# Projection stage: layer norm apply moved from VectorE to ScalarE, and the output bias moved into the attention stage's output matmul

A Trainium2 kernel in raw Bass, reviewed for correctness before it was run.

## The reference

~~~python
import numpy as np
import jax
import jax.numpy as jnp
def _softmax(x, axis=-1):
    return jax.nn.softmax(x, axis=axis)
def _gelu(x):
    return jax.nn.gelu(x, approximate=True)
def _silu(x):
    return jax.nn.silu(x)
def _sigmoid(x):
    return jax.nn.sigmoid(x)
def _layernorm(x, axis=-1, eps=1e-05):
    m = jnp.mean(x, axis=axis, keepdims=True)
    v = jnp.var(x, axis=axis, keepdims=True)
    return (x - m) / jnp.sqrt(v + eps)
def _scatter_add(tgt, idx, src, axis=0):
    return tgt.at[idx].add(src)
def _segment_sum(src, seg, n):
    return jax.ops.segment_sum(src, seg, n)
kernel_name = 'mk_adj_ffn_d1_adj_r2_f63699'
def setup_inputs(seed: int=0):
    np.random.seed(seed)
    _w = jnp.asarray
    def _rec_inputs():
        import jax
        import jax.numpy as jnp
        _gk = jax.random.key(seed)
        x = -0.0005207 + 1.001 * jax.random.normal(jax.random.fold_in(_gk, 1), (16, 512, 128), jnp.float32)
        _w = (1.0 + jnp.arange(512, dtype=jnp.float32)) ** (-0.5)
        _w = _w / _w.mean()
        _pij = jnp.clip(0.015625 * _w[:, None] * _w[None, :], 0.0, 1.0)
        _a = jax.random.uniform(jax.random.fold_in(_gk, 2), (16, 512, 512)) < _pij
        _a = jnp.logical_or(_a, jnp.eye(512, dtype=bool))
        _af = _a.astype(jnp.float32)
        _af = _af * jax.random.uniform(jax.random.fold_in(_gk, 3), (16, 512, 512), jnp.float32, 0.05, 1)
        adj = _af
        return (x, adj)
    x, adj = _rec_inputs()
    def _L0_gnn_setup():
        import math
        import jax, jax.numpy as jnp
        import numpy as np
        HIDDEN = 128
        HEADS = 8
        HEAD_DIM = HIDDEN // HEADS
        key = jax.random.key(seed)
        ks = jax.random.split(key, 8)
        b, n = (2, 2048)
        node_state = jax.random.normal(ks[0], (b, n, HIDDEN), dtype=jnp.float32)
        adjacency = jax.random.uniform(ks[1], (b, n, n), dtype=jnp.float32)
        s = 1.0 / math.sqrt(HIDDEN)
        Wq = jax.random.uniform(ks[2], (HIDDEN, HIDDEN), jnp.float32, -s, s)
        Wk = jax.random.uniform(ks[3], (HIDDEN, HIDDEN), jnp.float32, -s, s)
        Wv = jax.random.uniform(ks[4], (HIDDEN, HIDDEN), jnp.float32, -s, s)
        Wo = jax.random.uniform(ks[5], (HIDDEN, HIDDEN), jnp.float32, -s, s)
        bo = jax.random.uniform(ks[6], (HIDDEN,), jnp.float32, -s, s)
        return {'node_state': node_state, 'adjacency': adjacency, 'Wq': Wq, 'Wk': Wk, 'Wv': Wv, 'Wo': Wo, 'bo': bo}
    _L0_gnn_all = _L0_gnn_setup()
    _L0_gnn_in = {k: v for k, v in _L0_gnn_all.items() if k in ('Wq', 'Wk', 'Wv', 'Wo', 'bo')}
    del _L0_gnn_all
    def _L0_ffn_setup():
        import jax, jax.numpy as jnp
        import numpy as np
        N_EXPERTS = 8
        TOP_K = 2
        key = jax.random.key(seed)
        ks = jax.random.split(key, 5)
        B, T, C, E, H = (8, 1024, 128, 8, 341)
        scale = 1.0 / np.sqrt(C)
        return {'x': jax.random.normal(ks[0], (B, T, C), dtype=jnp.float32), 'router_w': jax.random.normal(ks[1], (E, C), dtype=jnp.float32) * scale, 'w1': jax.random.normal(ks[2], (E, H, C), dtype=jnp.float32) * scale, 'w2': jax.random.normal(ks[3], (E, C, H), dtype=jnp.float32) * (1.0 / np.sqrt(H)), 'w3': jax.random.normal(ks[4], (E, H, C), dtype=jnp.float32) * scale}
    _L0_ffn_all = _L0_ffn_setup()
    _L0_ffn_in = {k: v for k, v in _L0_ffn_all.items() if k in ('router_w', 'w1', 'w2', 'w3')}
    del _L0_ffn_all
    return {'x': x, 'adj': adj, 'L0_gnn_Wq': _L0_gnn_in['Wq'], 'L0_gnn_Wk': _L0_gnn_in['Wk'], 'L0_gnn_Wv': _L0_gnn_in['Wv'], 'L0_gnn_Wo': _L0_gnn_in['Wo'], 'L0_gnn_bo': _L0_gnn_in['bo'], 'L0_ffn_router_w': _L0_ffn_in['router_w'], 'L0_ffn_w1': _L0_ffn_in['w1'], 'L0_ffn_w2': _L0_ffn_in['w2'], 'L0_ffn_w3': _L0_ffn_in['w3']}
def reference(x, adj, L0_gnn_Wq, L0_gnn_Wk, L0_gnn_Wv, L0_gnn_Wo, L0_gnn_bo, L0_ffn_router_w, L0_ffn_w1, L0_ffn_w2, L0_ffn_w3):
    import jax
    import jax.numpy as jnp
    def _L0_gnn_ref(node_state, adjacency, Wq, Wk, Wv, Wo, bo):
        import math
        import jax, jax.numpy as jnp
        import numpy as np
        HIDDEN = 128
        HEADS = 8
        HEAD_DIM = HIDDEN // HEADS
        b, n, _ = node_state.shape
        def split_heads(x):
            return x.reshape(b, n, HEADS, HEAD_DIM).transpose(0, 2, 1, 3)
        q = split_heads(node_state @ Wq.T)
        k = split_heads(node_state @ Wk.T)
        v = split_heads(node_state @ Wv.T)
        scores = jnp.einsum('bhqd,bhkd->bhqk', q, k) / math.sqrt(HEAD_DIM)
        log_adj = jnp.log(adjacency + 1e-06)
        scores = scores + log_adj[:, None, :, :]
        attn = jax.nn.softmax(scores, axis=-1)
        out = jnp.einsum('bhqk,bhkd->bhqd', attn, v)
        out = out.transpose(0, 2, 1, 3).reshape(b, n, HIDDEN)
        return out @ Wo.T + bo
    def _L0_ffn_ref(x, router_w, w1, w2, w3):
        import jax, jax.numpy as jnp
        import numpy as np
        N_EXPERTS = 8
        TOP_K = 2
        B, T, C = x.shape
        flat = x.reshape(-1, C)
        logits = flat @ router_w.T
        probs = jax.nn.softmax(logits, axis=-1)
        topk_probs, topk_idx = jax.lax.top_k(probs, TOP_K)
        topk_probs = topk_probs / (jnp.sum(topk_probs, axis=-1, keepdims=True) + 1e-09)
        onehot = jax.nn.one_hot(topk_idx, N_EXPERTS, dtype=flat.dtype)
        gates = jnp.einsum('nk,nke->ne', topk_probs, onehot)
        h1 = jnp.einsum('nc,ehc->neh', flat, w1)
        h3 = jnp.einsum('nc,ehc->neh', flat, w3)
        h = jax.nn.silu(h1) * h3
        y = jnp.einsum('neh,ech->nec', h, w2)
        out = jnp.einsum('ne,nec->nc', gates, y)
        return out.reshape(B, T, C)
    x = x + _L0_gnn_ref(_layernorm(x, axis=-1), adj, L0_gnn_Wq, L0_gnn_Wk, L0_gnn_Wv, L0_gnn_Wo, L0_gnn_bo)
    x = x + _L0_ffn_ref(_layernorm(x, axis=-1), L0_ffn_router_w, L0_ffn_w1, L0_ffn_w2, L0_ffn_w3)
    return x
_drawn_inputs = setup_inputs
def setup_inputs(seed=0):
    import zlib
    import numpy as np
    out = dict(_drawn_inputs(seed))
    spreads = {}
    factors = {}
    for name, (base, spread) in spreads.items():
        noise = np.random.default_rng([zlib.crc32(name.encode()), seed]).standard_normal(out[name].shape)
        drawn = base * np.exp(spread * noise) if base else spread * noise
        out[name] = jnp.asarray(drawn.astype(out[name].dtype))
    for name, factor in factors.items():
        out[name] = (out[name] * factor).astype(out[name].dtype)
    return out
~~~

## The kernel before

This version passed the check below.

Parts that the change does not touch are left out, as marked.

~~~python
import concourse.bass as bass
from concourse import mybir
from contextlib import ExitStack
F32 = mybir.dt.float32
BF16 = mybir.dt.bfloat16
F32R = mybir.dt.float32r
ALU = mybir.AluOpType
ACT = mybir.ActivationFunctionType
AX = mybir.AxisListType
P = 128
GRAPHS, NODES, HID = 16, 512, 128
HEADS = 8
DH = HID // HEADS
TILES = NODES // P
SLOTS = 16
HALF = SLOTS // 2
GROUP = HEADS // 2
Q_PARTS = (0, 0, 0, 1, 1, 2)
K_PARTS = (0, 1, 2, 0, 1, 0)
ROWS = len(Q_PARTS) * DH
QK_DMAS = 16 * 2 * len(Q_PARTS)
ADJ_EPS = 1e-6
LN_EPS = 1e-5
EXPERTS, TOP = 8, 2
FFN = 341
FT = -(-FFN // P)
TOKENS = GRAPHS * NODES
BLOCK = 256
SUB = BLOCK // P
REGION = TOKENS + BLOCK
N_BLOCKS = TOP * TOKENS // BLOCK + EXPERTS
TRASH = EXPERTS * REGION
DEEP = 4
EARLY = 2
FIRST, TOKEN = HID, HID + 1
WIDE = HID + 2
CONSTANTS = 9
POOL_SLOTS = (1, 3, 5, 7, 9, 11, 13, 15)
RING = 8
LAG = 4
EXPS = 2 * SLOTS
N_POOL = len(POOL_SLOTS)
N_DVE = SLOTS - N_POOL
# ... lines 44 to 56 left out
class Chain:
    def __init__(self, eng, sem, base):
        self.eng, self.sem, self.base, self.n = eng, sem, base, 0
    def link(self, ins, m=None):
        self.n += 1
        ins.then_inc(self.sem, 1)
        if m is None:
            self.eng.wait_ge(self.sem, self.base + self.n)
        else:
# ... lines 66 to 68 left out
def place(nc, ctx):
    m = Memory()
    def sb(name, shape, dt=F32):
        return ctx.enter_context(nc.sbuf_tensor(name, shape, dt))
    def sem(name):
        return ctx.enter_context(nc.semaphore(name))
    m.x = sb("x_all", [P, GRAPHS * TILES, HID])
    m.v = sb("v_all", [P, GRAPHS, TILES * HID])
    m.qs = sb("q_stack", [P, 4, GROUP, NODES], BF16)
    m.ks = sb("k_stack", [P, 4, GROUP, NODES], BF16)
    m.adj = sb("adj_T", [P, 2, TILES, NODES])
    m.qk_loaded = [sem(f"qk_loaded{g}") for g in range(4)]
    m.adj_loaded = [sem(f"adj_loaded{u}") for u in (0, 1)]
    m.vp = sb("v_pad", [P, 2, TILES, HEADS, 32])
    m.ones_ready, m.vp_ready = sem("ones_ready"), sem("v_pad_ready")
    m.ident = sb("ident", [P, P])
    m.wq, m.wk, m.wv, m.wo = (sb(n, [P, HID]) for n in ("wqT", "wkT", "wvT", "woT"))
    m.bo = sb("bo_rows", [P, HID])
    m.router = sb("routerT", [P, EXPERTS])
    m.before = sb("before_me", [P, P])
    m.ones = sb("all_ones", [P, P])
    m.small = sb("small_constants", [P, 2 * EXPERTS + TILES])
    m.blocks = sb("block_numbers", [P, N_BLOCKS])
    m.gates = sb("gates", [P, GRAPHS * TILES, TOP])
    m.counts = sb("seen_before", [P, TILES + 1, EXPERTS])
    m.psum = ctx.enter_context(nc.psum_tensor("psum", [P, 8, 512], F32))
    m.xr = sb("block_rows", [P, DEEP, SUB, WIDE])
    m.w13 = sb("w13_block", [P, DEEP, 2, FT, P])
    m.w2 = sb("w2_block", [P, DEEP, FT, HID])
    m.number = sb("expert_of_block_f", [P, N_BLOCKS])
    m.exp_i = sb("expert_of_block", [1, N_BLOCKS], mybir.dt.uint32)
    m.src_i = sb("read_row", [1, N_BLOCKS], mybir.dt.uint32)
    m.w13_loaded = [sem(f"w13_loaded{q}") for q in range(DEEP)]
    m.w2_loaded = [sem(f"w2_loaded{q}") for q in range(DEEP)]
    m.const_in = sem("const_in")
    m.ident_ready = sem("ident_ready")
    return m
# ... lines 106 to 112 left out
                         src[:, cols]).then_inc(m.qk_loaded[buf], 16)
def stage_projections(nc, m, x_d, w_d, qk_d, adj_d):
    with ExitStack() as ctx:
        def sb(name, shape, dt=F32):
            return ctx.enter_context(nc.sbuf_tensor(name, shape, dt))
        def sem(name):
            return ctx.enter_context(nc.semaphore(name))
        stats = sb("ln_stats", [P, 2, TILES, 6])
        mv = sb("ln_mean_var", [P, 2, TILES, 2])
        var_eps = sb("ln_var_eps", [P, 2, TILES])
        minus_half = sb("minus_half", [P, TILES])
        rstd = sb("ln_rstd", [P, 2, TILES])
        xn = sb("xn", [P, 2, TILES, HID])
        xnT = sb("xnT", [P, 2, NODES])
        parts = sb("qk_parts", [P, 2, 6, NODES], BF16)
        rest = sb("qk_rest", [P, 2, 2, NODES])
        x_in, x_landed = [sem("x_in0"), sem("x_in1")], sem("x_landed")
        half_ready, stats_ready, mv_ready = sem("half_ready"), sem("stats_ready"), sem("mv_ready")
        var_ready, rstd_ready = sem("var_ready"), sem("rstd_ready")
        xn_ready, xnT_psum, xnT_ready = sem("xn_ready"), sem("xnT_psum"), sem("xnT_ready")
        q_psum, k_psum, v_psum = sem("q_psum"), sem("k_psum"), sem("v_psum")
        high_ready, rest_ready, mid_ready = sem("high_ready"), sem("rest_ready"), sem("mid_ready")
        low_ready, v_ready, biased = sem("low_ready"), sem("v_ready"), sem("residual_biased")
        stored = [sem("stacks_stored0"), sem("stacks_stored1")]
        AHEAD = 3
        def every_graph(body):
            def walk(eng):
                with eng.Fori(0, GRAPHS // 2 - 3) as n:
                    for u in (0, 1):
                        body(2 * n + u, n, u)
                for b in range(GRAPHS - 6, GRAPHS):
                    body(b, b // 2, b % 2)
            return walk
        def exists(b):
            return not isinstance(b, int) or b < GRAPHS
        with nc.Block() as block:
            @block.sync
            def _(sp):
                def load(b, u):
                    sp.dma_start(m.x[:, bass.ds(b * TILES, TILES), :],
                                 x_d[b, :, :].rearrange("(t p) c -> p t c", p=P)).then_inc(x_in[u], 16)
                def landed(n, u):
# ... lines 155 to 158 left out
                for t, d in ((m.wq, w_d[0]), (m.wk, w_d[1]), (m.wv, w_d[2]), (m.wo, w_d[3]),
                             (m.bo, w_d[4]), (m.router, w_d[5]), (m.before, w_d[6]),
                             (m.small, w_d[7]), (m.blocks, w_d[8])):
                    sp.dma_start(t[:, :], d).then_inc(m.const_in, 16)
                for b in range(AHEAD):
                    landed(b // 2, b % 2)
                    load(b + 2, b % 2)
                def body(b, n, u):
                    if exists(b + AHEAD):
                        landed(n + (u + AHEAD) // 2, (u + AHEAD) % 2)
                    if exists(b + AHEAD + 2):
                        load(b + AHEAD + 2, (u + AHEAD) % 2)
                    sp.wait_ge(low_ready, 2 * b + 2 + 4)
                    sp.dma_start(qk_d[b, :, :, :].rearrange("s p c -> p s c"),
                                 parts[:, u, :, :]).then_inc(stored[u], 16)
# ... lines 174 to 179 left out
                for u in (0, 1):
                    sp.wait_ge(stored[u], 16 * (GRAPHS // 2) + 16)
            @block.gpsimd
            def _(pool):
                pool.memset(m.ident[:, :], 0.0).then_inc(m.ident_ready, 1)
                pool.wait_ge(m.ident_ready, 1)
                pool.affine_select(out=m.ident[:, :], in_=m.ident[:, :], compare_op=ALU.not_equal,
                                   fill=1.0, base=0, pattern=[[-1, P]], channel_multiplier=1
                                   ).then_inc(m.ident_ready, 1)
                pool.memset(m.ones[:, :], 1.0).then_inc(half_ready, 1)
                pool.memset(m.counts[:, :, :], 0.0).then_inc(half_ready, 1)
                pool.memset(minus_half[:, :], -0.5).then_inc(half_ready, 1)
                pool.wait_ge(half_ready, 3)
                pool.sem_inc(m.ones_ready, 1)
                def invert(b, u):
                    pool.wait_ge(var_ready, b + 1)
                    pool.tensor_tensor(rstd[:, u, :], var_eps[:, u, :], minus_half[:, :],
                                       ALU.pow).then_inc(rstd_ready, 1)
                def body(b, n, u):
                    for j in range(2):
                        pool.wait_ge(mid_ready, 2 * b + j + 1)
                        pool.tensor_tensor(parts[:, u, 3 * j + 2, :], rest[:, u, j, :],
                                           parts[:, u, 3 * j + 1, :], ALU.subtract).then_inc(low_ready, 1)
                    xb = m.x[:, bass.ds(b * TILES, TILES), :]
                    pool.tensor_tensor(xb, xb, m.bo[:, :].unsqueeze(1).to_broadcast([P, TILES, HID]),
                                       ALU.add).then_inc(biased, 1)
                    if exists(b + AHEAD):
                        invert(b + AHEAD, (u + AHEAD) % 2)
                for b in range(AHEAD):
                    invert(b, b % 2)
                pool.wait_ge(m.const_in, CONSTANTS * 16)
                every_graph(body)(pool)
                pool.wait_ge(biased, GRAPHS)
            @block.vector
            def _(dve):
                def statistics(b, u, k):
                    if k == 0:
                        wait_alone(dve, m, x_landed, b + 1)
                        for t in range(TILES):
                            last = dve.bn_stats(stats[:, u, t, :], m.x[:, b * TILES + t, :])
                        last.then_inc(stats_ready, 1)
                    if k == 1:
                        wait_alone(dve, m, stats_ready, b + 1)
                        for t in range(TILES):
                            last = dve.bn_aggr(mv[:, u, t, :], stats[:, u, t, :])
                        last.then_inc(mv_ready, 1)
                    if k == 2:
                        dve.wait_ge(mv_ready, b + 1)
                        dve.tensor_scalar_add(var_eps[:, u, :], mv[:, u, :, 1], LN_EPS
                                              ).then_inc(var_ready, 1)
                def norm(b, u):
                    dve.wait_ge(rstd_ready, b + 1)
                    wait_pos(dve, xnT_psum, b - 1)
                    for t in range(TILES):
                        last = dve.tensor_scalar(xn[:, u, t, :], m.x[:, b * TILES + t, :],
                                                 mv[:, u, t, 0:1], rstd[:, u, t:t + 1],
                                                 ALU.subtract, ALU.mult)
                    last.then_inc(xn_ready, 1)
                def split_rest(b, u, j):
                    dve.wait_ge(high_ready, 2 * b + j + 1)
                    dve.wait_ge(low_ready, 2 * b + j + 1)
                    dve.tensor_tensor(rest[:, u, j, :], m.psum[:, 2 + 2 * j + u, :],
                                      parts[:, u, 3 * j, :], ALU.subtract).then_inc(rest_ready, 1)
                def split_mid(b, u, j):
                    dve.wait_ge(rest_ready, 2 * b + j + 1 + 4)
                    dve.tensor_copy(parts[:, u, 3 * j + 1, :], rest[:, u, j, :]).then_inc(mid_ready, 1)
                dve.memset(m.vp[:, :, :, :, :], 0.0).then_inc(m.vp_ready, 1)
                dve.wait_ge(m.vp_ready, 1)
                dve.memset(m.vp[:, :, :, :, DH:DH + 1], 1.0).then_inc(m.vp_ready, 1)
                dve.sem_inc(low_ready, 4)
                dve.sem_inc(rest_ready, 4)
                for b in range(AHEAD):
                    for k in range(3):
                        statistics(b, b % 2, k)
                    if b < AHEAD - 1:
                        norm(b, b % 2)
                def body(b, n, u):
                    far, v = exists(b + AHEAD), (u + AHEAD) % 2
                    split_rest(b, u, 0)
                    if far:
                        statistics(b + AHEAD, v, 0)
                    split_mid(b, u, 0)
                    split_rest(b, u, 1)
                    if far:
                        statistics(b + AHEAD, v, 1)
                    split_mid(b, u, 1)
                    if far:
                        statistics(b + AHEAD, v, 2)
                    if exists(b + AHEAD - 1):
                        norm(b + AHEAD - 1, u)
                every_graph(body)(dve)
            @block.tensor
            def _(pe):
                pe.wait_ge(m.ident_ready, 2)
                pe.wait_ge(m.const_in, CONSTANTS * 16)
                def turn(b, u):
                    pe.wait_ge(xn_ready, b + 1)
                    for t in range(TILES):
                        last = pe.transpose(m.psum[:, u, t * P:(t + 1) * P], xn[:, u, t, :], m.ident[:, :])
                    last.then_inc(xnT_psum, 1)
                def body(b, n, u):
                    pe.wait_ge(xnT_ready, b + 1)
# ... lines 282 to 285 left out
                    pe.matmul(m.psum[:, 4 + u, :], m.wk[:, :], xnT[:, u, :],
                              start=True, stop=True).then_inc(k_psum, 1)
                    if exists(b + 1):
                        turn(b + 1, 1 - u)
                    pe.wait_ge(v_ready, b + 1)
                    for t in range(TILES):
                        last = pe.matmul(m.psum[:, 6 + u, t * P:(t + 1) * P],
                                         xnT[:, u, t * P:(t + 1) * P], m.wv[:, :], start=True, stop=True)
                    last.then_inc(v_psum, 1)
                turn(0, 0)
                every_graph(body)(pe)
            @block.scalar
            def _(act):
                act.sem_inc(v_ready, 2)
                act.sem_inc(stored[0], 16)
                act.sem_inc(stored[1], 16)
                def turned(b, u):
                    act.wait_ge(xnT_psum, b + 1)
                    wait_pos(act, v_psum, b - 1)
                    act.copy(xnT[:, u, :], m.psum[:, u, :]).then_inc(xnT_ready, 1)
                def body(b, n, u):
                    act.wait_ge(stored[u], 16 * n + 16)
                    act.wait_ge(q_psum, b + 1)
                    act.copy(parts[:, u, 0, :], m.psum[:, 2 + u, :]).then_inc(high_ready, 1)
                    act.wait_ge(k_psum, b + 1)
                    act.copy(parts[:, u, 3, :], m.psum[:, 4 + u, :]).then_inc(high_ready, 1)
                    if exists(b + 1):
                        turned(b + 1, 1 - u)
                    act.wait_ge(v_psum, b + 1)
                    act.copy(m.v[:, b, :], m.psum[:, 6 + u, :]).then_inc(v_ready, 1)
                act.wait_ge(m.ones_ready, 1)
                act.copy(m.ks[ROWS:ROWS + 3, :, :, :].rearrange("p g h c -> p (g h c)"),
                         m.ones[ROWS:ROWS + 3, 0:1].to_broadcast([3, 4 * GROUP * NODES])
                         ).then_inc(m.ones_ready, 1)
                turned(0, 0)
                every_graph(body)(act)
def expert(sp, m, j):
    return sp.value_load(m.exp_i[0:1, bass.ds(j, 1)], min_val=0, max_val=EXPERTS - 1)
def w13_in(sp, m, w13_d, e, q):
    sp.dma_start(m.w13[:, q, :, :, :].rearrange("p a t h -> p (a t h)"),
                 w13_d[bass.ds(e, 1), :, :].squeeze(0)).then_inc(m.w13_loaded[q], 16)
def w2_in(sp, m, w2_d, e, q):
    sp.dma_start(m.w2[:, q, :, :].rearrange("p t c -> p (t c)"),
                 w2_d[bass.ds(e, 1), :, :].squeeze(0)).then_inc(m.w2_loaded[q], 16)
class Tables:
    def __init__(self, nc, ctx, m, rows_d, w13_d, w2_d):
        def sb(name, shape, dt=F32):
            return ctx.enter_context(nc.sbuf_tensor(name, shape, dt))
# ... lines 334 to 348 left out
        self.e_ready, self.cnt_psum, self.chain, self.ends_ready, self.tab_ready, self.ends = (
            ctx.enter_context(nc.semaphore(n)) for n in (
                "empty_rows_ready", "counts_summed", "table_chain", "ends_ready", "table_ready",
                "region_ends_emptied"))
    def empty_rows(self, pool):
# ... lines 354 to 356 left out
        pool.tensor_scalar(empty[:, :, TOKEN], m.small[:, 2 * EXPERTS:2 * EXPERTS + SUB],
                           float(TOKENS), 1.0, ALU.add, ALU.mult).then_inc(self.e_ready, 1)
    def tensor(self, pe):
        pe.matmul(self.m.psum[:, 2, 0:EXPERTS], self.m.ones[:, :], self.m.counts[:, TILES, :],
                  start=True, stop=True).then_inc(self.cnt_psum, 1)
    def vector(self, dve):
# ... lines 363 to 367 left out
        L = Chain(dve, self.chain, 0).link
# ... lines 369 to 411 left out
def stage_attention(nc, m, adj_d, qk_d, rows_d, w13_d, w2_d):
    with ExitStack() as ctx:
        def sb(name, shape, dt=F32):
            return ctx.enter_context(nc.sbuf_tensor(name, shape, dt))
        def sem(name):
            return ctx.enter_context(nc.semaphore(name))
# ... lines 418 to 470 left out
        ST = [m.psum[:, 0, :], m.psum[:, 1, :]]
        SM = [m.psum[:, 2:4, :], m.psum[:, 4:6, :]]
        OT = m.psum[:, 6, :]
        MISC = m.psum[:, 7, :]
        CHOICE_AT = ((2, 0), (2, 1), (3, 0), (4, 0), (4, 1), (5, 0),
                     (6, 0), (6, 1), (7, 0), (8, 0), (8, 1), (9, 0))
        CHOICE = len(CHOICE_AT)
        STATS_AT = ((9, 0), (10, 0), (10, 1))
        PICK_AT = ((10, 0), (10, 1), (11, 0), (12, 0))
        RANKS = MISC[:, P:P + TILES * EXPERTS]
# ... lines 481 to 497 left out
        with nc.Block() as block:
# ... lines 499 to 534 left out
            def _(pool):
# ... lines 536 to 538 left out
                def product(b, n, u, s):
# ... lines 540 to 542 left out
                    pool.tensor_tensor(ex[:, s % RING, :, :], ex[:, s % RING, :, :],
                                       adj[:, u, s % HALF // 2, :].unsqueeze(1).to_broadcast([P, 2, NODES]),
                                       ALU.mult).then_inc(made_pool, 1)
                def scatter(c, cu, i):
                    if i == 0:
                        wait_alone(pool, m, pos_ready, c + 1)
                    t, k = i // TOP, i % TOP
                    pool.indirect_dma_start(
                        rows_d[:, :], bass.IndirectOffsetOnAxis(ap=pos2[:, cu, t, k:k + 1], axis=0),
                        xn[:, cu, t, :], None).then_inc(scattered[cu], 16)
                def body(b, n, u, scores, maxima, tail, route, rows):
                    v, nv = 1 - u, n + u
                    for s in range(SLOTS):
# ... lines 556 to 559 left out
                        if maxima and s == 8:
                            wait_alone(pool, m, adj_loaded[v], 16 * nv + 16)
                            pool.tensor_scalar(adj[:, v, :, :], adj[:, v, :, :], ADJ_EPS, 1.0,
                                               ALU.add, ALU.mult).then_inc(adj_ready, 1)
                        if tail and s == 11:
                            pool.wait_ge(var_ready, b)
# ... lines 566 to 568 left out
                for u in (0, 1):
                    pool.wait_ge(scattered[u], 16 * TILES * TOP * GRAPHS // 2)
            @block.scalar
            def _(act):
# ... lines 573 to 576 left out
                def max_high(b, g):
                    act.wait_ge(mt_psum, 2 * b + g + 1)
                    act.copy(mx_parts[:, g, 0, :], MISC[0:16, 0:P]).then_inc(mt_high, 1)
                def norm(c, cn, cu):
                    wait_alone(act, m, scattered[cu], 16 * TILES * TOP * cn)
                    wait_alone(act, m, shift_ready, c + 1)
                    for t in range(TILES):
                        last = act.activation(xn[:, cu, t, 0:HID], m.x[:, c * TILES + t, :], ACT.Identity,
                                              bias=minus_mean[:, t:t + 1], scale=rstd[:, t:t + 1])
                    last.then_inc(xn_ready, 1)
                def place_v(b, u):
                    wait_pos(act, pv_done, HALF * (b - 1))
# ... lines 589 to 591 left out
                def body(b, n, u, scores, maxima, tail, route, rows):
                    for s in range(SLOTS):
# ... lines 594 to 600 left out
                        if s == 0 and route:
                            act.wait_ge(xnT_psum, b - 1)
                            wait_pos(act, lg_psum, b - 2)
                            act.copy(xnT[:, :], MISC).then_inc(xnT_ready, 1)
                        if s == 3 and tail:
                            values_copy(b - 1, 1)
# ... lines 607 to 613 left out
                        if s == 7 and tail:
                            act.wait_ge(at_psum, b)
                            wait_pos(act, wo_psum, b - 1)
                            act.copy(anT[:, :], MISC).then_inc(at_ready, 1)
                        if s == 9 and tail:
                            act.wait_ge(wo_psum, b)
                            act.copy(m.x[:, bass.ds((b - 1) * TILES, TILES), :],
                                     MISC.rearrange("p (t c) -> p t c", t=TILES)).then_inc(x1_ready, 1)
                        if s == 13 and tail:
                            norm(b - 1, n - (1 - u), 1 - u)
# ... lines 624 to 629 left out
            def _(dve):
# ... lines 631 to 633 left out
                def low_parts(b, g, k):
                    i = 2 * b + g
                    if k == 0:
                        dve.wait_ge(mt_high, i + 1)
                        dve.tensor_tensor(mx_rest[:, g, :], MISC[0:16, 0:P], mx_parts[:, g, 0, :],
                                          ALU.subtract).then_inc(mt_rest, 1)
                    if k == 1:
                        dve.wait_ge(mt_rest, i + 1)
                        dve.tensor_copy(mx_parts[:, g, 1, :], mx_rest[:, g, :]).then_inc(mt_mid, 1)
                    if k == 2:
                        dve.wait_ge(mt_mid, i + 1)
                        dve.tensor_tensor(mx_parts[:, g, 2, :], mx_rest[:, g, :], mx_parts[:, g, 1, :],
                                          ALU.subtract).then_inc(mt_low, 1)
                def normalise(b, g, k):
                    i = 2 * b + g
# ... lines 649 to 652 left out
                    if k == 1:
# ... lines 654 to 657 left out
                        dve.tensor_tensor(out, t[:, :, :, 0:DH],
                                          rec[:, :, :].unsqueeze(3).to_broadcast([P, TILES, GROUP, DH]),
                                          ALU.mult).then_inc(an_ready, 1)
                def norm_stats(c, k):
                    if k == 0:
# ... lines 663 to 671 left out
                    if k == 2:
                        dve.wait_ge(mv_ready, c + 1)
                        dve.tensor_scalar_add(var_eps[:, :], mv[:, :, 1], LN_EPS).then_inc(var_ready, 1)
                def norm_shift(c):
                    dve.wait_ge(rstd_ready, c + 1)
                    dve.scalar_tensor_tensor(minus_mean[:, :], mv[:, :, 0], -1.0, rstd[:, :],
                                             ALU.mult, ALU.mult).then_inc(shift_ready, 1)
                lg = MISC[:, 0:TILES * EXPERTS].rearrange("p (t e) -> p t e", e=EXPERTS)
                def shift_logits(c, k):
# ... lines 681 to 684 left out
                    if k == 1:
                        dve.wait_ge(lmax_ready, c + 1)
                        dve.tensor_tensor(prob[:, :, :], lg,
                                          lmax[:, :].unsqueeze(2).to_broadcast([P, TILES, EXPERTS]),
                                          ALU.add).then_inc(lg_read, 1)
                def choose(c, cu, k):
                    if k == 0:
# ... lines 692 to 734 left out
                def pick_rows(c, cu, k):
                    if k == 0:
                        dve.wait_ge(rank_psum, c + 1)
                        dve.tensor_tensor(rank[:, :, :], RANKS.rearrange("p (t e) -> p t e", e=EXPERTS),
                                          m.small[:, EXPERTS:2 * EXPERTS].unsqueeze(1).to_broadcast(
                                              [P, TILES, EXPERTS]), ALU.add).then_inc(rank_read, 1)
                    if k == 1:
                        dve.wait_ge(rank_read, c + 1)
# ... lines 743 to 753 left out
                def body(b, n, u, scores, maxima, tail, route, rows):
                    for s in range(SLOTS):
                        for half in (0, 1):
# ... lines 757 to 762 left out
                            if half == 1 and scores and s not in POOL_SLOTS:
# ... lines 764 to 766 left out
                                dve.tensor_tensor(ex[:, s % RING, :, :], ex[:, s % RING, :, :],
                                                  adj[:, u, s % HALF // 2, :].unsqueeze(1).to_broadcast(
                                                      [P, 2, NODES]), ALU.mult).then_inc(made_dve, 1)
                            if route and s == 0:
                                shift_logits(b - 2, half)
# ... lines 772 to 787 left out
                every_window(body)(dve)
                dve.wait_ge(pos_ready, GRAPHS)
                tables.vector(dve)
            @block.tensor
            def _(pe):
                def body(b, n, u, scores, maxima, tail, route, rows):
# ... lines 794 to 809 left out
                    def turn_max(bb, g, buf):
                        pe.wait_ge(max_done, SLOTS * bb + HALF * g + HALF)
                        pe.transpose(MISC[0:16, 0:P], mx[:, buf, :], m.ident[:, :]).then_inc(mt_psum, 1)
                    def turn_values(bb, g):
                        pe.wait_ge(osb_ready, 2 * bb + g + 1)
# ... lines 815 to 818 left out
                    for s in range(SLOTS):
# ... lines 820 to 862 left out
                                pe.wait_ge(lg_read, b - 1)
                            turn_values(b - 1, 1)
                        if s == 7 and tail:
                            pe.wait_ge(an_ready, 2 * b)
                            for t in range(TILES):
                                last = pe.transpose(MISC[:, t * P:(t + 1) * P], an[:, t, :], m.ident[:, :])
                            last.then_inc(at_psum, 1)
                        if s == 9 and tail:
                            pe.wait_ge(at_ready, b)
                            pe.matmul(MISC, m.ident[:, :],
                                      m.x[:, bass.ds((b - 1) * TILES, TILES), :].rearrange(
                                          "p t c -> p (t c)"), start=True, stop=False)
                            for t in range(TILES):
                                last = pe.matmul(MISC[:, t * P:(t + 1) * P], anT[:, t * P:(t + 1) * P],
                                                 m.wo[:, :], start=False, stop=(t == TILES - 1))
                            last.then_inc(wo_psum, 1)
                        if s == 11 and tail:
                            wait_pos(pe, x1_ready, b)
                        if s == 11 and route:
                            pe.wait_ge(chosen, CHOICE * (b - 1))
                            pe.matmul(RANKS, m.before[:, :], given[:, :, :].rearrange("p t e -> p (t e)"),
                                      start=True, stop=False)
                            pe.matmul(RANKS, m.ones[:, :],
                                      m.counts[:, 0:TILES, :].rearrange("p t e -> p (t e)"),
                                      start=False, stop=True).then_inc(rank_psum, 1)
                        if s == 11 and maxima:
                            turn_max(b + 1, 0, 2 * v)
# ... lines 890 to 895 left out
                        if s == 15 and tail:
                            if scores:
                                pe.wait_ge(an_ready, 2 * b + 1)
                            elif route:
                                pe.wait_ge(rank_read, b - 1)
                            pe.wait_ge(xn_ready, b)
                            for t in range(TILES):
                                last = pe.transpose(MISC[:, t * P:(t + 1) * P], xn[:, 1 - u, t, 0:HID],
                                                    m.ident[:, :])
                            last.then_inc(xnT_psum, 1)
                every_window(body)(pe)
                pe.wait_ge(chosen, CHOICE * GRAPHS)
                tables.tensor(pe)
def stage_experts(nc, m, w13_d, w2_d, rows_d, outs_d):
    with ExitStack() as ctx:
        def sb(name, shape, dt=F32):
            return ctx.enter_context(nc.sbuf_tensor(name, shape, dt))
        def sem(name):
            return ctx.enter_context(nc.semaphore(name))
        NB = N_BLOCKS
# ... lines 916 to 933 left out
        H = [m.psum[:, 0:FT, :], m.psum[:, FT:2 * FT, :]]
        XT, Y = m.psum[:, 6, :], m.psum[:, 7, :]
# ... lines 936 to 952 left out
        with nc.Block() as block:
            @block.gpsimd
            def _(pool):
                def step(j, r, q):
# ... lines 957 to 962 left out
                    for t in range(SUB):
                        pool.indirect_dma_start(
                            outs_d[:, :], bass.IndirectOffsetOnAxis(ap=dest[:, q, t:t + 1], axis=0),
                            yr[:, q, t, :], None).then_inc(y_out[q], 16)
                every_block(step)(pool)
                for q in range(DEEP):
                    pool.wait_ge(y_out[q], 16 * SUB * (NB // DEEP))
            @block.vector
            def _(dve):
                dve.sem_inc(hid_ready, 2)
                dve.sem_inc(act_ready, 2)
                def split_weights(j, r, q):
# ... lines 975 to 979 left out
                    dve.wait_ge(w_high, j + 1)
                    dve.tensor_tensor(low, whole, high.bitcast(F32), ALU.subtract).then_inc(w_split, 1)
                def split_rows(j, q):
                    dve.wait_ge(xT_ready, j + 1)
# ... lines 984 to 988 left out
                def step(j, r, q):
# ... lines 990 to 996 left out
                    dve.tensor_scalar(second[:, q, :], xr[:, q, :, FIRST], m.number[:, bass.ds(j, 1)],
                                      float(TOKENS), ALU.not_equal, ALU.mult).then_inc(off_ready, 1)
                    dve.wait_ge(off_ready, j + 1)
                    if q % 2:
# ... lines 1001 to 1005 left out
                        dve.tensor_tensor(dest[:, q, :], second[:, q, :], odd_empty[:, q, :],
                                          ALU.add).then_inc(dest_ready, 1)
                    else:
                        dve.tensor_tensor(dest[:, q, :], second[:, q, :], xr[:, q, :, TOKEN],
                                          ALU.add).then_inc(dest_ready, 1)
                    if not is_int(j, NB - 1):
                        split_rows(nxt[0], nxt[2])
                    dve.wait_ge(act_ready, j + 1 + 2)
                    wait_pos(dve, y_psum, j - 1)
                    dve.tensor_tensor(hid[:, q % 2, :, :], act1[:, q % 2, :, :],
                                      H[q % 2][:, :, BLOCK:2 * BLOCK], ALU.mult).then_inc(hid_ready, 1)
                split_weights(0, 0, 0)
                split_rows(0, 0)
# ... lines 1019 to 1100 left out
def stage_combine(nc, m, outs_d, out_d):
    with ExitStack() as ctx:
        def sb(name, shape, dt=F32):
            return ctx.enter_context(nc.sbuf_tensor(name, shape, dt))
        def sem(name):
            return ctx.enter_context(nc.semaphore(name))
# ... lines 1107 to 1117 left out
        with nc.Block() as block:
            @block.sync
            def _(sp):
# ... lines 1121 to 1138 left out
                for q in range(DEEP):
                    sp.wait_ge(stored[q], 16 * (GRAPHS // DEEP))
            @block.scalar
            def _(act):
# ... lines 1143 to 1169 left out
def build(nc, x, adjT, wq, wk, wv, wo, bo, router, before, small, blocks, w13, w2, out):
    with ExitStack() as ctx:
        m = place(nc, ctx)
        qk = nc.dram_tensor("qk_parts_dram", [GRAPHS, 6, P, NODES], BF16).ap()
        rows = nc.dram_tensor("rows_by_expert", [TRASH + BLOCK, WIDE], F32).ap()
        outs = nc.dram_tensor("outs_by_choice", [TOP * TOKENS + 2 * BLOCK, HID], F32).ap()
        stage_projections(nc, m, x, (wq, wk, wv, wo, bo, router, before, small, blocks), qk, adjT)
        stage_attention(nc, m, adjT, qk, rows, w13, w2)
        stage_experts(nc, m, w13, w2, rows, outs)
        stage_combine(nc, m, outs, out)
def layout(x, adj, Wq, Wk, Wv, Wo, bo, router_w, w1, w2, w3):
    import numpy as np
    c = np.ascontiguousarray
    by_place = np.arange(HID).reshape(HEADS, DH).T.reshape(-1)
    w13 = np.zeros((EXPERTS, HID, 2, FT * P), np.float32)
    w13[:, :, 0, :FFN] = w1.transpose(0, 2, 1)
    w13[:, :, 1, :FFN] = w3.transpose(0, 2, 1)
    w2p = np.zeros((EXPERTS, FT * P, HID), np.float32)
    w2p[:, :FFN, :] = w2.transpose(0, 2, 1)
    small = np.zeros((P, 2 * EXPERTS + TILES), np.float32)
    small[:, :EXPERTS] = np.arange(EXPERTS)
    small[:, EXPERTS:2 * EXPERTS] = np.arange(EXPERTS) * REGION
    small[:, 2 * EXPERTS:] = np.arange(NODES).reshape(TILES, P).T
    return {
        "x": c(x), "adjT": c(adj.transpose(0, 2, 1)),
        "wq": c(Wq[by_place].T), "wk": c(Wk[by_place].T), "wv": c(Wv.T), "wo": c(Wo.T),
        "bo": c(np.broadcast_to(bo, (P, HID))), "router": c(router_w.T),
        "before": np.triu(np.ones((P, P), np.float32), 1),
        "small": small,
        "blocks": c(np.broadcast_to(np.arange(N_BLOCKS, dtype=np.float32), (P, N_BLOCKS))),
        "w13": w13.reshape(EXPERTS, HID, 2 * FT * P),
        "w2": c(w2p.reshape(EXPERTS, FT, P, HID).transpose(0, 2, 1, 3)).reshape(EXPERTS, P, FT * HID),
    }
def kernel(x, adj, L0_gnn_Wq, L0_gnn_Wk, L0_gnn_Wv, L0_gnn_Wo, L0_gnn_bo, L0_ffn_router_w,
           L0_ffn_w1, L0_ffn_w2, L0_ffn_w3):
    import numpy as np
    import concourse.bacc as bacc
    from concourse.bass_utils import run_bass_kernel_spmd
    given = (x, adj, L0_gnn_Wq, L0_gnn_Wk, L0_gnn_Wv, L0_gnn_Wo, L0_gnn_bo, L0_ffn_router_w,
             L0_ffn_w1, L0_ffn_w2, L0_ffn_w3)
    arrays = layout(*(np.asarray(a) for a in given))
    nc = bacc.Bacc("TRN2", target_bir_lowering=False, num_devices=1)
    args = {k: nc.dram_tensor(k, a.shape, mybir.dt.from_np(a.dtype), kind="ExternalInput").ap()
            for k, a in arrays.items()}
    out = nc.dram_tensor("out", (GRAPHS, NODES, HID), F32, kind="ExternalOutput").ap()
# ... lines 1215 to 1218 left out
~~~

## The change

The change takes load off VectorE and GpSimd in the projection stage. VectorE now computes only the small per-row shift −mean·rstd, and ScalarE applies the layer norm as one `Identity` activation per tile with per-partition bias and scale. The output bias no longer costs a GpSimd pass over `m.x`: it becomes a one-row matmul of `m.ones[0:1, :]` against a tiled bias, accumulated in the same PSUM group as the residual and the output projection.

~~~diff
--- before.py
+++ after.py
@@ -82,9 +82,9 @@
     m.vp = sb("v_pad", [P, 2, TILES, HEADS, 32])
     m.ones_ready, m.vp_ready = sem("ones_ready"), sem("v_pad_ready")
     m.ident = sb("ident", [P, P])
     m.wq, m.wk, m.wv, m.wo = (sb(n, [P, HID]) for n in ("wqT", "wkT", "wvT", "woT"))
-    m.bo = sb("bo_rows", [P, HID])
+    m.bo = sb("bo_of_tiles", [1, TILES * HID])
     m.router = sb("routerT", [P, EXPERTS])
     m.before = sb("before_me", [P, P])
     m.ones = sb("all_ones", [P, P])
     m.small = sb("small_constants", [P, 2 * EXPERTS + TILES])
@@ -121,8 +121,9 @@
         mv = sb("ln_mean_var", [P, 2, TILES, 2])
         var_eps = sb("ln_var_eps", [P, 2, TILES])
         minus_half = sb("minus_half", [P, TILES])
         rstd = sb("ln_rstd", [P, 2, TILES])
+        minus_mean = sb("ln_minus_mean_rstd", [P, 2, TILES])
         xn = sb("xn", [P, 2, TILES, HID])
         xnT = sb("xnT", [P, 2, NODES])
         parts = sb("qk_parts", [P, 2, 6, NODES], BF16)
         rest = sb("qk_rest", [P, 2, 2, NODES])
@@ -131,9 +132,9 @@
         var_ready, rstd_ready = sem("var_ready"), sem("rstd_ready")
         xn_ready, xnT_psum, xnT_ready = sem("xn_ready"), sem("xnT_psum"), sem("xnT_ready")
         q_psum, k_psum, v_psum = sem("q_psum"), sem("k_psum"), sem("v_psum")
         high_ready, rest_ready, mid_ready = sem("high_ready"), sem("rest_ready"), sem("mid_ready")
-        low_ready, v_ready, biased = sem("low_ready"), sem("v_ready"), sem("residual_biased")
+        low_ready, v_ready, shift_ready = sem("low_ready"), sem("v_ready"), sem("shift_ready")
         stored = [sem("stacks_stored0"), sem("stacks_stored1")]
         AHEAD = 3
         def every_graph(body):
             def walk(eng):
@@ -199,18 +200,13 @@
                     for j in range(2):
                         pool.wait_ge(mid_ready, 2 * b + j + 1)
                         pool.tensor_tensor(parts[:, u, 3 * j + 2, :], rest[:, u, j, :],
                                            parts[:, u, 3 * j + 1, :], ALU.subtract).then_inc(low_ready, 1)
-                    xb = m.x[:, bass.ds(b * TILES, TILES), :]
-                    pool.tensor_tensor(xb, xb, m.bo[:, :].unsqueeze(1).to_broadcast([P, TILES, HID]),
-                                       ALU.add).then_inc(biased, 1)
                     if exists(b + AHEAD):
                         invert(b + AHEAD, (u + AHEAD) % 2)
                 for b in range(AHEAD):
                     invert(b, b % 2)
-                pool.wait_ge(m.const_in, CONSTANTS * 16)
                 every_graph(body)(pool)
-                pool.wait_ge(biased, GRAPHS)
             @block.vector
             def _(dve):
                 def statistics(b, u, k):
                     if k == 0:
@@ -226,16 +222,12 @@
                     if k == 2:
                         dve.wait_ge(mv_ready, b + 1)
                         dve.tensor_scalar_add(var_eps[:, u, :], mv[:, u, :, 1], LN_EPS
                                               ).then_inc(var_ready, 1)
-                def norm(b, u):
+                def norm_shift(b, u):
                     dve.wait_ge(rstd_ready, b + 1)
-                    wait_pos(dve, xnT_psum, b - 1)
-                    for t in range(TILES):
-                        last = dve.tensor_scalar(xn[:, u, t, :], m.x[:, b * TILES + t, :],
-                                                 mv[:, u, t, 0:1], rstd[:, u, t:t + 1],
-                                                 ALU.subtract, ALU.mult)
-                    last.then_inc(xn_ready, 1)
+                    dve.scalar_tensor_tensor(minus_mean[:, u, :], mv[:, u, :, 0], -1.0, rstd[:, u, :],
+                                             ALU.mult, ALU.mult).then_inc(shift_ready, 1)
                 def split_rest(b, u, j):
                     dve.wait_ge(high_ready, 2 * b + j + 1)
                     dve.wait_ge(low_ready, 2 * b + j + 1)
                     dve.tensor_tensor(rest[:, u, j, :], m.psum[:, 2 + 2 * j + u, :],
@@ -251,9 +243,9 @@
                 for b in range(AHEAD):
                     for k in range(3):
                         statistics(b, b % 2, k)
                     if b < AHEAD - 1:
-                        norm(b, b % 2)
+                        norm_shift(b, b % 2)
                 def body(b, n, u):
                     far, v = exists(b + AHEAD), (u + AHEAD) % 2
                     split_rest(b, u, 0)
                     if far:
@@ -265,9 +257,9 @@
                     split_mid(b, u, 1)
                     if far:
                         statistics(b + AHEAD, v, 2)
                     if exists(b + AHEAD - 1):
-                        norm(b + AHEAD - 1, u)
+                        norm_shift(b + AHEAD - 1, u)
                 every_graph(body)(dve)
             @block.tensor
             def _(pe):
                 pe.wait_ge(m.ident_ready, 2)
@@ -298,8 +290,14 @@
             def _(act):
                 act.sem_inc(v_ready, 2)
                 act.sem_inc(stored[0], 16)
                 act.sem_inc(stored[1], 16)
+                def norm(b, u):
+                    wait_alone(act, m, shift_ready, b + 1)
+                    for t in range(TILES):
+                        last = act.activation(xn[:, u, t, :], m.x[:, b * TILES + t, :], ACT.Identity,
+                                              bias=minus_mean[:, u, t:t + 1], scale=rstd[:, u, t:t + 1])
+                    last.then_inc(xn_ready, 1)
                 def turned(b, u):
                     act.wait_ge(xnT_psum, b + 1)
                     wait_pos(act, v_psum, b - 1)
                     act.copy(xnT[:, u, :], m.psum[:, u, :]).then_inc(xnT_ready, 1)
@@ -312,12 +310,16 @@
                     if exists(b + 1):
                         turned(b + 1, 1 - u)
                     act.wait_ge(v_psum, b + 1)
                     act.copy(m.v[:, b, :], m.psum[:, 6 + u, :]).then_inc(v_ready, 1)
+                    if exists(b + AHEAD - 1):
+                        norm(b + AHEAD - 1, u)
                 act.wait_ge(m.ones_ready, 1)
                 act.copy(m.ks[ROWS:ROWS + 3, :, :, :].rearrange("p g h c -> p (g h c)"),
                          m.ones[ROWS:ROWS + 3, 0:1].to_broadcast([3, 4 * GROUP * NODES])
                          ).then_inc(m.ones_ready, 1)
+                norm(0, 0)
+                norm(1, 1)
                 turned(0, 0)
                 every_graph(body)(act)
 def expert(sp, m, j):
     return sp.value_load(m.exp_i[0:1, bass.ds(j, 1)], min_val=0, max_val=EXPERTS - 1)
@@ -871,8 +873,9 @@
                             pe.wait_ge(at_ready, b)
                             pe.matmul(MISC, m.ident[:, :],
                                       m.x[:, bass.ds((b - 1) * TILES, TILES), :].rearrange(
                                           "p t c -> p (t c)"), start=True, stop=False)
+                            pe.matmul(MISC, m.ones[0:1, :], m.bo[:, :], start=False, stop=False)
                             for t in range(TILES):
                                 last = pe.matmul(MISC[:, t * P:(t + 1) * P], anT[:, t * P:(t + 1) * P],
                                                  m.wo[:, :], start=False, stop=(t == TILES - 1))
                             last.then_inc(wo_psum, 1)
@@ -1192,9 +1195,9 @@
     small[:, 2 * EXPERTS:] = np.arange(NODES).reshape(TILES, P).T
     return {
         "x": c(x), "adjT": c(adj.transpose(0, 2, 1)),
         "wq": c(Wq[by_place].T), "wk": c(Wk[by_place].T), "wv": c(Wv.T), "wo": c(Wo.T),
-        "bo": c(np.broadcast_to(bo, (P, HID))), "router": c(router_w.T),
+        "bo": np.tile(bo, TILES)[None], "router": c(router_w.T),
         "before": np.triu(np.ones((P, P), np.float32), 1),
         "small": small,
         "blocks": c(np.broadcast_to(np.arange(N_BLOCKS, dtype=np.float32), (P, N_BLOCKS))),
         "w13": w13.reshape(EXPERTS, HID, 2 * FT * P),
~~~

## The check

The check is the build for the chip, then a run in the instruction-level simulator with its race detector on. The run must end, and the outputs must be finite and agree with the reference within bounds. The ways it can end:

A. it passes
B. a data race: two accesses to the same memory (SBUF, PSUM or DRAM) that nothing orders, a PSUM bank conflict among them
C. a semaphore race: a wait that different increments can meet, or an increment or clear that is not ordered with a wait and can change what the wait sees
D. deadlock or hang: instructions wait on each other for ever, whether the build finds the cycle, the simulator stops, or the run times out
E. NaN or inf turns up in an output or on the way
F. wrong values: finite, but they differ from the reference by more than the check allows
G. a read of memory that was never written or still holds another tile's data, or an access out of bounds
H. the build refuses the kernel: no space, an operand or instruction that the hardware rules do not allow, or a check of the builder such as low-precision accumulation
I. the chip stops the program with an error

## The review, before the run

**rstd, the slot under most suspicion.** `rstd` is `[P, 2, TILES]`. GpSimd writes slot b % 2 in `invert`. The readers are now VectorE (`norm_shift`) and ScalarE (`norm`, `scale=rstd[:, u, t:t + 1]`). `invert` waits only on `pool.wait_ge(var_ready, b + 1)`, which VectorE raises. In the old version VectorE was the only reader, so its program order placed `norm(0)` before `statistics(2, 0, 2)`. That made `var_ready` cover the reuse.

Steady state: `invert(b+3)` overwrites the slot of graph b+1, which ScalarE reads in its body(b−1).
- `var_ready` = b+4 comes from VectorE body(b), after `split_rest(b, u, 1)`.
- That split waits `high_ready >= 2b+2`, and ScalarE raises it in body(b), after `norm(b+1)`. This reuse is ordered.

Prologue: GpSimd runs `for b in range(AHEAD): invert(b, b % 2)` with AHEAD = 3.
- `invert(2, 0)` writes `rstd[:, 0, :]`, the slot that holds graph 0, once `var_ready >= 3`.
- VectorE reaches 3 after statistics(0), norm_shift(0), statistics(1), norm_shift(1), statistics(2).
- Those steps wait on `x_landed`, `stats_ready`, `mv_ready` and `rstd_ready`. From the visible code, SP, VectorE and GpSimd raise these, and none depends on ScalarE.

Nothing orders that read before the GpSimd write. The `high_ready` link that protects later trips does not exist yet. ScalarE also starts late: it first copies `4 * GROUP * NODES` = 8192 elements per lane into `m.ks`. At about 0.83 ns per element (the Trainium skill, "ScalarE: Activation LUTs") that is near 7 µs. The overwrite can therefore land first, giving graph 0 the scale of graph 2. `norm(1, 1)` is safe, because slot 1 is next written by `invert(3)` in body(0), behind `high_ready >= 2`.

**minus_mean.** `norm_shift(2, 0)` runs at the end of VectorE body(0), after waiting for `high_ready` from ScalarE body(0), so `norm(0)` has read its slot. Later trips follow the same way. Safe.

**xn.** The explicit `wait_pos(dve, xnT_psum, b - 1)` is gone. ScalarE runs `norm(b+2)` after `turned(b+1)`, which waits `xnT_psum >= b+2`, so PE has finished with graph b's slot. Safe.

**mv, var_eps.** `mv` is now read by VectorE alone, and `var_eps` is unchanged. Safe.

**Counts and deadlock.** `shift_ready` and `xn_ready` reach 16: two in the prologue plus bodies 0 to 13. ScalarE body(b) waits for `norm_shift(b+2)`. That needs `high_ready` values raised earlier in the same ScalarE body, and `invert(b+2)` from GpSimd body(b−1), or from the prologue when b = 0. PE's `turn(b+1)` needs `norm(b+1)` from ScalarE body(b−1), or from the prologue. No cycle.

**Dropped GpSimd waits.** The `const_in` wait is no longer needed for `m.bo`. PE still waits `CONSTANTS * 16`, and later readers follow PE transitively. The constant DMA count is still nine. Removing `biased` leaves no unfinished write to `m.x`.

**Bias matmul.** The stationary operand is `[1, 128]`, the moving operand `[1, 512]`, and the output is one full bank. `start=True` is only on the identity matmul, so the bias and the four `m.wo` matmuls accumulate. Host layout `np.tile(bo, TILES)[None]` is `[1, 512]` and matches column order t·128+c. Safe.

**Numerics.** x·rstd − mean·rstd in fp32 is well conditioned for inputs with mean near 0, and the attention stage already uses this form.

**Space.** `m.bo` grows from 512 B to 2 KiB per partition, and `minus_mean` adds 32 B. The stage-wide tensors come to about 150 KiB, so a refusal is unlikely, although some per-stage allocations are not visible.

Least trusted place: the prologue's `invert(2, 0)` against ScalarE's `norm(0, 0)` on `rstd[:, 0, :]`.

Chances: A 5%, B 87%, C 1%, D 1%, E 0.5%, F 3%, G 0.5%, H 1.5%, I 0.5%.

Forecast: B.

## The result

The version failed with a data race.

~~~text
RaceCondition: Single-core race (core 0)
WRITE(ln_rstd) without proper synchronization with prior op READ(ln_rstd) which is Activation instruction #2, but this WRITE is only synchronized with Activation instructions through #0.
Prior Instruction I-760 : ACT Activation wait:S[shift_ready]>=1 out=[dt.float32@xn_set:[[1024, 128], [1, 128]]] in=[dt.float32@x_all_set:[[8192, 128], [1, 128]], dt.float32@ln_minus_mean_rstd_set:[[8, 128], [1, 1]], dt.float32@ln_rstd_set:[[8, 128], [1, 1]], 0] func=ActivationFunctionType.Identity 
Current Instruction I-214 :  PL TensorTensor wait:S[var_ready]>=3 out=[dt.float32@ln_rstd_set:[[8, 128], [1, 4]]] in=[dt.float32@ln_var_eps_set:[[8, 128], [1, 4]], dt.float32@minus_half_set:[[4, 128], [1, 4]]] op=AluOpType.pow  update:S[rstd_ready]++1
~~~

## The repair

A later version passed the same check. Against the failing version:

~~~diff
--- before.py
+++ after.py
@@ -187,18 +187,19 @@
                 pool.affine_select(out=m.ident[:, :], in_=m.ident[:, :], compare_op=ALU.not_equal,
                                    fill=1.0, base=0, pattern=[[-1, P]], channel_multiplier=1
                                    ).then_inc(m.ident_ready, 1)
                 pool.memset(m.ones[:, :], 1.0).then_inc(half_ready, 1)
                 pool.memset(m.counts[:, :, :], 0.0).then_inc(half_ready, 1)
                 pool.memset(minus_half[:, :], -0.5).then_inc(half_ready, 1)
                 pool.wait_ge(half_ready, 3)
                 pool.sem_inc(m.ones_ready, 1)
                 def invert(b, u):
+                    wait_pos(pool, xn_ready, b - 1)
                     pool.wait_ge(var_ready, b + 1)
                     pool.tensor_tensor(rstd[:, u, :], var_eps[:, u, :], minus_half[:, :],
                                        ALU.pow).then_inc(rstd_ready, 1)
                 def body(b, n, u):
                     for j in range(2):
                         pool.wait_ge(mid_ready, 2 * b + j + 1)
                         pool.tensor_tensor(parts[:, u, 3 * j + 2, :], rest[:, u, j, :],
                                            parts[:, u, 3 * j + 1, :], ALU.subtract).then_inc(low_ready, 1)
                     if exists(b + AHEAD):
@@ -307,22 +308,22 @@
                     act.copy(parts[:, u, 0, :], m.psum[:, 2 + u, :]).then_inc(high_ready, 1)
                     act.wait_ge(k_psum, b + 1)
                     act.copy(parts[:, u, 3, :], m.psum[:, 4 + u, :]).then_inc(high_ready, 1)
                     if exists(b + 1):
                         turned(b + 1, 1 - u)
                     act.wait_ge(v_psum, b + 1)
                     act.copy(m.v[:, b, :], m.psum[:, 6 + u, :]).then_inc(v_ready, 1)
                     if exists(b + AHEAD - 1):
                         norm(b + AHEAD - 1, u)
+                    if isinstance(b, int) and b < GRAPHS - 2:
+                        act.copy(m.ks[ROWS:ROWS + 3, b - GRAPHS + 6, :, :].rearrange("p h c -> p (h c)"),
+                                 m.ones[ROWS:ROWS + 3, 0:1].to_broadcast([3, GROUP * NODES]))
                 act.wait_ge(m.ones_ready, 1)
-                act.copy(m.ks[ROWS:ROWS + 3, :, :, :].rearrange("p g h c -> p (g h c)"),
-                         m.ones[ROWS:ROWS + 3, 0:1].to_broadcast([3, 4 * GROUP * NODES])
-                         ).then_inc(m.ones_ready, 1)
                 norm(0, 0)
                 norm(1, 1)
                 turned(0, 0)
                 every_graph(body)(act)
 def expert(sp, m, j):
     return sp.value_load(m.exp_i[0:1, bass.ds(j, 1)], min_val=0, max_val=EXPERTS - 1)
 def w13_in(sp, m, w13_d, e, q):
     sp.dma_start(m.w13[:, q, :, :, :].rearrange("p a t h -> p (a t h)"),
                  w13_d[bass.ds(e, 1), :, :].squeeze(0)).then_inc(m.w13_loaded[q], 16)
~~~

## Which parts matter

Each of these was run through the same check:

- only the part of the repair at lines 196 to 196 (from `pool.wait_ge(var_ready, b + 1)`) of the failing version: passed the check
- only the part of the repair at lines 316 to 319 (from `act.wait_ge(m.ones_ready, 1)`) of the failing version: failed with a data race, as before

## Why

The fault is a write-after-read on slot 0 of `rstd` that lost its ordering when the reader moved to another engine.

`rstd` holds two graphs. GpSimd fills slot b % 2 in `invert`. The prologue makes three calls, `for b in range(AHEAD): invert(b, b % 2)` with `AHEAD = 3`, so `invert(2, 0)` reuses the slot that `invert(0, 0)` filled. Its only wait in the failing version is `pool.wait_ge(var_ready, b + 1)`, which for b = 2 is `var_ready` >= 3.

VectorE raises `var_ready` to 3 in `statistics(2, 0, 2)`. Before the change, VectorE also ran `norm(0, 0)`, the last reader of slot 0, earlier in its own stream. The third increment therefore implied that the read was over, and the wait covered the reuse without naming it.

After the change, VectorE runs only `norm_shift(0, 0)` at that place. The other read, `scale=rstd[:, u, t:t + 1]`, is on ScalarE in `norm(0, 0)`, behind `shift_ready` >= 1. In the code as printed, ScalarE raises nothing that VectorE or GpSimd waits for before `invert(2, 0)`.

The message says this. The read is the `Activation` with `wait:S[shift_ready]>=1`, which is `norm(b)` for b = 0. The write is the `TensorTensor` with `wait:S[var_ready]>=3`, which is `invert(2, 0)`. It is "only synchronized with Activation instructions through #0", while the read is instruction #2. The read is listed as the prior operation, so the tool reports a missing order, not a wrong value that it saw.

By the code, later trips were ordered already. `invert(b+3)` waits for `var_ready` >= b+4, which VectorE raises after `split_rest(b, u, 1)`. That split waits for `high_ready` >= 2b+2, which ScalarE raises after `norm(b+1)`. Only the prologue lacks this link.

The cure is `wait_pos(pool, xn_ready, b - 1)` in `invert`. The body of `wait_pos` is not printed; by its name and uses it waits only for a positive count. For b = 2 it then waits for `xn_ready` >= 1, and ScalarE raises that on the last of the four activations of `norm(0, 0)`. For b = 0 and 1 there is nothing to wait for. The wait orders the write after the reads have completed, so it is a real cure and not a way to quiet the checker. It adds no cycle: `norm(0, 0)` needs `ones_ready` from GpSimd before its inverts, and `shift_ready`, which rests on `invert(0, 0)`.

The runs of parts agree. The wait alone passed. The other part, which moves the fill of `m.ks` out of the ScalarE prologue into late trips, alone failed with a data race as before. It shortens the time ScalarE spends before `norm(0, 0)`, and time is not an order.

The evidence does not settle whether any run of the failing version would have given wrong outputs. Since the run stopped at this pair, and the wait covers every trip, the claim that later trips were already safe rests on reading the code.

## On a chip

It could do harm: the Trainium skill, "Trainium Architecture — The Big Picture", says that the engines run independently and that unsynchronised access to the same memory is a real hazard. If the GpSimd write landed before ScalarE read the slot, tiles of graph 0 would be scaled with graph 2's `rstd` and give finite wrong values with no error. Whether the timing on a chip would ever fall that way was not run.

## The review in hindsight

The review named the right letter, the right tensor and the right pair. The deciding step was to ask what the old wait had really covered: "In the old version VectorE was the only reader, so its program order placed `norm(0)` before `statistics(2, 0, 2)`." It then walked the prologue separately from the steady state and found that "The `high_ready` link that protects later trips does not exist yet."

One side argument was not needed for the verdict. The review used the long fill of `m.ks`, "near 7 µs", to say that the overwrite can land first. The tool lists the read as the prior operation, and the run with that fill moved away still failed. The missing order alone decided the case, so the timing estimate was not needed.

## What to carry to other kernels

When a read moves from one engine to another, list every semaphore wait that protected the buffer's reuse, and ask whether it held only because the old reader and the signaller shared one instruction stream. Check prologue trips apart from the steady state: with two slots and three trips ahead, the first reuse falls in the prologue, where the loop's usual links may not exist yet. Check that the overwrite waits, at the right count, for a semaphore raised after every reader of the old value, on whichever engine, has finished; making the reader start earlier does not order anything, as the run of that part alone shows.
